# A change to a kernel

A Trainium2 kernel in Tile for eight cores. Each change is traced through the code before it is run; then its result is given, and at the end why.

## The inputs

From the reference program:

~~~python
kernel_name = 'mk_conv_seq_d2_conv_nchw512_ab2378'
~~~

The reference program's inputs, by name, type and shape, before any split over the cores:

~~~text
x: bfloat16 [8, 512, 32, 32]
L0_conv_norm_w: bfloat16 [512]
L0_conv_norm_b: bfloat16 [512]
L0_conv_qkv_w: bfloat16 [1536, 512]
L0_conv_qkv_b: bfloat16 [1536]
L0_conv_proj_w: bfloat16 [512, 512]
L0_conv_proj_b: bfloat16 [512]
L1_conv_gn_w: bfloat16 [512]
L1_conv_gn_b: bfloat16 [512]
L1_conv_proj_w: bfloat16 [1536, 512]
L1_conv_proj_b: bfloat16 [1536]
L1_conv_out_w: bfloat16 [512, 512]
L1_conv_out_b: bfloat16 [512]
~~~

## The kernel

This version passes the check below.

~~~python
import contextlib
from concourse import mybir
from concourse.libnrt import PhysicalAddress, get_dma_mask_from_physical, logical_to_physical_core_id
from concourse.masks import make_identity
BF = mybir.dt.bfloat16
F32 = mybir.dt.float32
ALU = mybir.AluOpType
ACT = mybir.ActivationFunctionType
ET = mybir.EngineType
EPS = 1e-5
SCALE = 0.125
def input_shard_spec():
    return {"x": (("core_a", "core_b", "hbm"), None, None, None)}
def kernel(tc, ins, outs):
    nc = tc.nc
    PE, DVE, POOL, SCA, SP = nc.tensor, nc.vector, nc.gpsimd, nc.scalar, nc.sync
    x_in = ins["x"].rearrange("b (k p) h w -> p (b k) (h w)", p=128)
    out_v = outs[0].rearrange("r (k p) h w -> p r k (h w)", p=128)
    with contextlib.ExitStack() as stack:
        const = stack.enter_context(tc.sbuf_pool(name="const", bufs=1))
        wts = stack.enter_context(tc.sbuf_pool(name="wts", bufs=1))
        act = stack.enter_context(tc.sbuf_pool(name="act", bufs=1))
        pp = stack.enter_context(tc.sbuf_pool(name="pp", bufs=8))
        sm = stack.enter_context(tc.sbuf_pool(name="sm", bufs=3))
        psS = stack.enter_context(tc.psum_pool(name="psS", bufs=2))
        psO = stack.enter_context(tc.psum_pool(name="psO", bufs=1))
        psM = stack.enter_context(tc.psum_pool(name="psM", bufs=2))
        manual = stack.enter_context(contextlib.ExitStack())
        manual.enter_context(tc.manual_schedule(engines={ET.PE}))
        def m_tile():
            return psM.tile([128, 512], F32, name="ps_m", tag="m")
        obank = [psO.tile([128, 2, 256], F32, name=f"obank{i}") for i in range(2)]
        def s_tile():
            return psS.tile([128, 2, 512], F32, name="ps_s", tag="s")
        ident = const.tile([128, 128], BF, name="ident")
        make_identity(nc, ident[:])
        warm = const.tile([128, 1], F32, name="warm")
        DVE.memset(warm[:], 0.0)
        SCA.activation(warm[:], warm[:], ACT.Exp)
        xs = [act.tile([128, 1024], BF, name=f"xs{k}") for k in range(4)]
        for k in range(4):
            SP.dma_start(out=xs[k][:], in_=x_in[:, k, :])
        wn = {}
        def load_w(L, eng):
            wq = ins["L0_conv_qkv_w"] if L == 0 else ins["L1_conv_proj_w"]
            wp = ins["L0_conv_proj_w"] if L == 0 else ins["L1_conv_out_w"]
            t = wts.tile([128, 4, 4, 512], BF, name=f"wn{L}", tag="big")
            wn[L] = t
            for s in (1, 0, 2, 3):
                if s == 3:
                    eng.dma_start(out=t[:, s], in_=wp.rearrange("(t p) c -> p t c", p=128))
                elif L == 0:
                    eng.dma_start(out=t[:, s], in_=wq[s * 512:(s + 1) * 512].rearrange("(t p) c -> p t c", p=128))
                else:
                    v = wq.rearrange("(t two s d) c -> two s d t c", two=2, s=3, d=64)
                    for two in range(2):
                        eng.dma_start(out=t[two * 64:(two + 1) * 64, s], in_=v[two, s])
        vec = const.tile([48, 128], BF, name="vec")
        def rows(name):
            return ins[name].rearrange("(t p) -> t p", p=128)
        SCA.dma_start(out=vec[0:4], in_=rows("L0_conv_norm_w"))
        SCA.dma_start(out=vec[4:8], in_=rows("L0_conv_norm_b"))
        SCA.dma_start(out=vec[8:20], in_=rows("L0_conv_qkv_b"))
        SCA.dma_start(out=vec[20:24], in_=rows("L0_conv_proj_b"))
        load_w(0, SP)
        POOL.dma_start(out=vec[24:28], in_=rows("L1_conv_gn_w"))
        POOL.dma_start(out=vec[28:32], in_=rows("L1_conv_gn_b"))
        pb = ins["L1_conv_proj_b"].rearrange("(t two s d) -> s t two d", two=2, s=3, d=64)
        for s in range(3):
            POOL.dma_start(out=vec[32 + 4 * s:36 + 4 * s].rearrange("t (two d) -> t two d", two=2), in_=pb[s])
        POOL.dma_start(out=vec[44:48], in_=rows("L1_conv_out_b"))
        def group_matrix(name, val):
            g = const.tile([128, 128], F32, name=name)
            POOL.memset(g[:], val)
            gv = g[:].rearrange("p (g e) -> p g e", e=16)
            POOL.affine_select(out=gv, in_=gv, compare_op=ALU.is_ge, fill=0.0, base=0,
                               pattern=[[-16, 8], [0, 16]], channel_multiplier=1)
            POOL.affine_select(out=gv, in_=gv, compare_op=ALU.is_ge, fill=0.0, base=15,
                               pattern=[[16, 8], [0, 16]], channel_multiplier=-1)
            return g
        G = group_matrix("G", 1.0 / 16.0)
        G34 = group_matrix("G34", 0.75 / 16.0)
        GS = group_matrix("GS", 1.0 / 16384.0)
        ones = const.tile([128, 1], BF, name="ones")
        POOL.memset(ones[:], 1.0)
        mhalf = const.tile([128, 4], F32, name="mhalf")
        POOL.memset(mhalf[:], -0.5)
        WT = {}
        for L in range(2):
            for s in range(4):
                WT[L, s] = wts.tile([128, 4, 512], BF, name=f"WT{L}_{s}")
        def w_transpose(L, s, half, evac, big):
            if big:
                pv = s_tile()[:].rearrange("p a b -> p (a b)").bitcast(BF)[:, 0:1024]
            else:
                pv = m_tile()[:].bitcast(BF)
            pv = pv.rearrange("p (k t o) -> p k t o", k=4, t=2)
            for t in range(2):
                for k in range(4):
                    PE.transpose(pv[:, k, t, :], wn[L][:, s, 2 * half + t, k * 128:(k + 1) * 128], ident[:])
            dst = WT[L, s][:, :, half * 256:(half + 1) * 256]
            src = pv.rearrange("p k t o -> p k (t o)")
            if evac == "act":
                SCA.copy(out=dst, in_=src)
            else:
                DVE.tensor_copy(out=dst, in_=src)
        vecT = const.tile([128, 48], F32, name="vecT")
        vecB = const.tile([128, 48], BF, name="vecB")
        biasT, biasB, bprime = {}, {}, {}
        for L in range(2):
            biasT[L] = const.tile([128, 12], F32, name=f"biasT{L}")
            biasB[L] = const.tile([128, 4], BF, name=f"biasB{L}")
            bprime[L] = const.tile([128, 4], F32, name=f"bprime{L}")
        def bias_block(L, ss):
            vo = 24 * L
            ps = m_tile()
            for s in ss:
                for o in range(4):
                    for k in range(4):
                        PE.matmul(ps[:, s * 4 + o:s * 4 + o + 1], WT[L, s][:, k, o * 128:(o + 1) * 128],
                                  vecB[:, vo + 4 + k:vo + 5 + k], start=(k == 0), stop=(k == 3))
                sl = slice(s * 4, s * 4 + 4)
                DVE.tensor_tensor(out=biasT[L][:, sl], in0=ps[:, sl], in1=vecT[:, vo + 8 + s * 4:vo + 12 + s * 4], op=ALU.add)
                if s == 2:
                    DVE.tensor_copy(out=biasB[L][:], in_=biasT[L][:, 8:12])
        def bprime_block(L):
            ps = m_tile()
            for o in range(4):
                for k in range(4):
                    PE.matmul(ps[:, o:o + 1], WT[L, 3][:, k, o * 128:(o + 1) * 128], biasB[L][:, k:k + 1],
                              start=(k == 0), stop=(k == 3))
            DVE.tensor_tensor(out=bprime[L][:], in0=ps[:, 0:4], in1=vecT[:, 24 * L + 20:24 * L + 24], op=ALU.add)
        def gn_scale(L, ps):
            gs = sm.tile([128, 4, 2], F32, name=f"gs{L}", tag="gs", bufs=1)
            DVE.tensor_copy(out=gs[:], in_=ps)
            va = sm.tile([128, 4], F32, name=f"va{L}", tag="va", bufs=1)
            DVE.tensor_tensor(out=va[:], in0=gs[:, :, 0], in1=gs[:, :, 0], op=ALU.mult)
            DVE.scalar_tensor_tensor(out=va[:], in0=gs[:, :, 1], scalar=EPS, in1=va[:], op0=ALU.add, op1=ALU.subtract)
            rs = sm.tile([128, 4], F32, name=f"rs{L}", tag="rs", bufs=1)
            POOL.tensor_tensor(out=rs[:], in0=va[:], in1=mhalf[:], op=ALU.pow)
            a = sm.tile([128, 4], F32, name=f"ga{L}", tag="ga", bufs=1)
            DVE.tensor_tensor(out=a[:], in0=rs[:], in1=vecT[:, 24 * L:24 * L + 4], op=ALU.mult)
            return gs, a
        def gn_apply(L, src, gs, a):
            hs = [act.tile([128, 1024], BF, name=f"h{L}_{k}", tag=f"h{k}") for k in range(4)]
            for half in range(2):
                sl = slice(half * 512, half * 512 + 512)
                for k in range(4):
                    DVE.tensor_scalar(out=hs[k][:, sl], in0=src[k][:, sl], scalar1=gs[:, k, 0:1], scalar2=a[:, k:k + 1],
                                      op0=ALU.subtract, op1=ALU.mult)
            return hs
        y1 = [act.tile([128, 1024], BF, name=f"y1_{k}") for k in range(4)]
        sqj = act.tile([128, 1024], BF, name="sqj")
        mv = sm.tile([128, 4, 2], F32, name="mv", tag="mv", bufs=1)
        m2 = sm.tile([128, 4], F32, name="m2", tag="m2", bufs=1)
        for k in (0, 2, 3):
            st = sm.tile([128, 2, 6], F32, name=f"st{k}", tag=f"st{k}", bufs=1)
            for half in range(2):
                DVE.bn_stats(out=st[:, half, :], in_=xs[k][:, half * 512:(half + 1) * 512])
            DVE.bn_aggr(out=mv[:, k, :], in_=st[:].rearrange("p a b -> p (a b)"))
        SCA.activation(sqj[:], xs[1][:], ACT.Copy, scale=1.0 / 1024.0, accum_out=mv[:, 1, 0:1])
        SCA.activation(sqj[:], xs[1][:], ACT.Square, scale=1.0 / 32.0, accum_out=mv[:, 1, 1:2])
        DVE.tensor_tensor(out=m2[:], in0=mv[:, :, 0], in1=mv[:, :, 0], op=ALU.mult)
        DVE.memset(m2[:, 1:2], 0.0)
        ps = m_tile()
        pvec = ps[:].bitcast(BF)[:, 0:48]
        PE.transpose(pvec, vec[:], ident[0:48, 0:48])
        DVE.tensor_copy(out=vecT[:], in_=pvec)
        DVE.tensor_copy(out=vecB[:], in_=pvec)
        w_transpose(0, 1, 0, "act", True)
        psg = m_tile()
        psgv = psg[:, 0:8].rearrange("p (k c) -> p k c", c=2)
        PE.matmul(psgv, G[:], mv[:], start=True, stop=False, skip_group_check=True)
        PE.matmul(psgv[:, :, 1], G[:], m2[:], start=False, stop=True, skip_group_check=True)
        gs0, a0 = gn_scale(0, psgv)
        w_transpose(0, 0, 0, "act", True)
        w_transpose(0, 1, 1, "act", True)
        w_transpose(0, 0, 1, "act", True)
        bias_block(0, (1, 0))
        st1 = [sm.tile([128, 3, 6], F32, name=f"st1_{k}", tag=f"st1_{k}", bufs=1) for k in range(4)]
        lastsum = sm.tile([128, 4, 2], F32, name="lastsum", tag="lastsum", bufs=1)
        ps1 = {}
        def gn1_partial():
            mv1 = sm.tile([128, 4, 2], F32, name="mv1", tag="mv1", bufs=1)
            for k in range(4):
                DVE.bn_aggr(out=mv1[:, k, :], in_=st1[k][:].rearrange("p a b -> p (a b)"))
            m21 = sm.tile([128, 4], F32, name="m21", tag="m21", bufs=1)
            DVE.tensor_tensor(out=m21[:], in0=mv1[:, :, 0], in1=mv1[:, :, 0], op=ALU.mult)
            DVE.tensor_tensor(out=mv1[:, :, 1], in0=m21[:], in1=mv1[:, :, 1], op=ALU.add)
            t = s_tile()
            ps1[0] = t[:, 0, 0:8].rearrange("p (k c) -> p k c", c=2)
            PE.matmul(ps1[0], G34[:], mv1[:], start=True, stop=False)
        def layer(L, h, order, plan, emit_out):
            vo = 24 * L
            qT = [act.tile([128, 1024], BF, name=f"qT{L}_{p}", tag=f"qT{p}") for p in range(4)]
            kT = [act.tile([128, 1024], BF, name=f"kT{L}_{p}", tag=f"kT{p}") for p in range(4)]
            V = {}
            for jp in range(4):
                for hh in range(2):
                    V[jp, hh] = act.tile([128, 2, 4, 64], BF, name=f"V{L}_{jp}_{hh}", tag=f"V{jp}_{hh}")
            def qk(s, p, half, eng="dve"):
                ps = m_tile()
                for k in range(4):
                    PE.matmul(ps[:], WT[L, s][:, k, p * 128:(p + 1) * 128], h[k][:, half * 512:(half + 1) * 512],
                              start=(k == 0), stop=(k == 3))
                dst = (qT if s == 0 else kT)[p][:, half * 512:(half + 1) * 512]
                bias = biasT[L][:, s * 4 + p:s * 4 + p + 1]
                if eng == "act":
                    SCA.activation(dst, ps[:], ACT.Identity, bias=bias)
                else:
                    DVE.tensor_scalar(out=dst, in0=ps[:], scalar1=bias, scalar2=None, op0=ALU.add)
            def vb(jp, hh):
                ps = m_tile()[:].rearrange("p (j c) -> p j c", j=2)
                for j2 in range(2):
                    jt = jp * 2 + j2
                    for k in range(4):
                        PE.matmul(ps[:, j2, :], h[k][:, jt * 128:(jt + 1) * 128], WT[L, 2][:, k, hh * 256:(hh + 1) * 256],
                                  start=(k == 0), stop=(k == 3))
                DVE.tensor_copy(out=V[jp, hh][:], in_=ps.rearrange("p j (h d) -> p j h d", d=64))
            OT = {}
            for iq in range(4):
                OT[iq] = act.tile([128, 4, 256], BF, name=f"OT{L}_{iq}", tag=f"OT{iq}")
            den = act.tile([128, 16, 4], F32, name=f"den{L}", tag=f"den{L}")
            def s_step(p, iq, jp):
                ps = s_tile()
                for j2 in range(2):
                    jt = jp * 2 + j2
                    for c in range(2):
                        for hd in range(2):
                            r = slice(hd * 64, hd * 64 + 64)
                            PE.matmul(ps[c * 64:c * 64 + 64, hd, j2 * 256:(j2 + 1) * 256],
                                      kT[p][r, jt * 128 + c * 64:jt * 128 + c * 64 + 64],
                                      qT[p][r, iq * 256:(iq + 1) * 256], start=True, stop=True)
                P = pp.tile([128, 2, 2, 256], BF, name="P", tag="P")
                SCA.activation(P[:].rearrange("p a b c -> p (a b c)"), ps[:].rearrange("p a b -> p (a b)"),
                               ACT.Exp, scale=SCALE)
                return P
            otiles, asum, tsum, rexp = {}, {}, {}, {}
            def fl(t):
                return t[:].rearrange("p a b c -> p (a b c)")
            def presum(u, jp, P, Pprev):
                last = (u == 15)
                if jp == 1:
                    a = sm.tile([128, 2, 2, 256], BF, name="a01", tag="a01", bufs=2)
                    (DVE if last else POOL).tensor_tensor(out=fl(a), in0=fl(Pprev), in1=fl(P), op=ALU.add)
                    asum[u] = a
                elif jp == 3:
                    b = sm.tile([128, 2, 2, 256], BF, name="a23", tag="a23", bufs=1)
                    DVE.tensor_tensor(out=fl(b), in0=fl(Pprev), in1=fl(P), op=ALU.add)
                    DVE.tensor_tensor(out=fl(asum[u]), in0=fl(asum[u]), in1=fl(b), op=ALU.add)
            def av_step(u, p, iq, jp, P):
                if jp == 0:
                    otiles[u] = (obank[0][:, u % 2, :], obank[1][:, u % 2, :])
                o = otiles[u]
                for j2 in range(2):
                    for half in range(2):
                        for hd in range(2):
                            hg = 2 * p + hd
                            r = slice(half * 64, half * 64 + 64)
                            PE.matmul(o[half][hd * 64:hd * 64 + 64], V[jp, hg // 4][r, j2, hg % 4, :],
                                      P[r, hd, j2, :], start=(jp == 0 and j2 == 0), stop=(jp == 3 and j2 == 1),
                                      skip_group_check=True)
                if jp == 3:
                    t = sm.tile([128, 256], F32, name="t", tag="t")
                    DVE.tensor_copy(out=t[:], in_=o[0])
                    DVE.tensor_tensor(out=t[:], in0=o[1], in1=t[:], op=ALU.add)
                    tsum[u] = t
            def den_block(u):
                ps = m_tile()
                a = asum.pop(u)
                for hd in range(2):
                    for it in range(2):
                        for j2 in range(2):
                            PE.matmul(ps[:, hd * 2 + it:hd * 2 + it + 1], a[:, hd, j2, it * 128:(it + 1) * 128], ones[:],
                                      start=(j2 == 0), stop=(j2 == 1))
                DVE.tensor_copy(out=den[:, u, :], in_=ps[:, 0:4])
                ri = sm.tile([128, 4], F32, name="ri", tag="ri")
                DVE.reciprocal(out=ri[:], in_=den[:, u, :])
                rb = sm.tile([128, 2, 2, 64], BF, name="rb", tag="rb")
                (DVE if u == 15 else POOL).tensor_copy(
                    out=rb[:], in_=ri[:].rearrange("p (h t) -> p t h", h=2).unsqueeze(3).broadcast_to([128, 2, 2, 64]))
                rexp[u] = rb
            def norm_block(u, p, iq):
                pv = m_tile()[:].bitcast(BF)[:, 0:256].rearrange("p (t c) -> p t c", t=2)
                rb = rexp.pop(u)
                for it in range(2):
                    PE.transpose(pv[:, it, :], rb[:, it].rearrange("p h d -> p (h d)"), ident[:])
                DVE.tensor_tensor(out=OT[iq][:, p, :], in0=pv.rearrange("p t c -> p (t c)"), in1=tsum.pop(u)[:], op=ALU.mult)
            def proj(iq, o2):
                ps = m_tile()[:].rearrange("p (o t) -> p o t", o=2)
                for oo in range(2):
                    o = o2 * 2 + oo
                    for k in range(4):
                        PE.matmul(ps[:, oo, :], WT[L, 3][:, k, o * 128:(o + 1) * 128], OT[iq][:, k, :],
                                  start=(k == 0), stop=(k == 3))
                for oo in range(2):
                    o = o2 * 2 + oo
                    emit_out(iq, o, ps[:, oo, :], bprime[L][:, o:o + 1])
            pend = {}
            def proj_begin(iq):
                ps = s_tile()[:].rearrange("p a (b t) -> p (a b) t", b=2)
                pend[iq] = ps
                for o in range(4):
                    for k in range(3):
                        PE.matmul(ps[:, o, :], WT[L, 3][:, k, o * 128:(o + 1) * 128], OT[iq][:, k, :],
                                  start=(k == 0 and o % 2 == 0), stop=False, skip_group_check=True)
            def proj_end(iq):
                ps = pend.pop(iq)
                for o in range(4):
                    PE.matmul(ps[:, o, :], WT[L, 3][:, 3, o * 128:(o + 1) * 128], OT[iq][:, 3, :], start=False,
                              stop=(o % 2 == 1), skip_group_check=True)
                for o in range(4):
                    emit_out(iq, o, ps[:, o, :], bprime[L][:, o:o + 1])
            env = dict(qk=qk, vb=vb, proj=proj, bprime=lambda: bprime_block(L), bias=lambda ss: bias_block(L, ss),
                       proj_begin=proj_begin, proj_end=proj_end)
            fill, tail = plan(env)
            qk(1, 0, 0)
            qk(0, 0, 0, "act")
            qk(1, 0, 1)
            qk(0, 0, 1, "act")
            steps = [(u, p, iq, jp) for u, (p, iq) in enumerate(order) for jp in range(4)]
            for u, (p, iq) in enumerate(order):
                if u < 15:
                    fill.setdefault(4 * u + 8, []).append(lambda u=u: den_block(u))
                    fill.setdefault(4 * u + 10, []).insert(0, lambda u=u, p=p, iq=iq: norm_block(u, p, iq))
            Ps = {}
            N = len(steps)
            for n in range(N + 4):
                if n < N:
                    u, p, iq, jp = steps[n]
                    Ps[n] = s_step(p, iq, jp)
                    presum(u, jp, Ps[n], Ps.get(n - 1))
                for f in fill.get(n, []):
                    f()
                if 0 <= n - 2 < N:
                    u, p, iq, jp = steps[n - 2]
                    av_step(u, p, iq, jp, Ps[n - 2])
            den_block(15)
            for f in tail[0]:
                f()
            norm_block(15, *order[15])
            for f in tail[1]:
                f()
        def mk(env, L):
            fill = {}
            def at(n, f, *a):
                fill.setdefault(n, []).append(lambda: f(*a))
            qk, vb = env["qk"], env["vb"]
            at(0, w_transpose, L, 2, 0, "act", False)
            at(0, vb, 0, 0)
            at(1, vb, 1, 0)
            at(2, w_transpose, L, 2, 1, "dve", False)
            at(2, vb, 2, 0)
            at(3, vb, 3, 0)
            at(4, env["bias"], (2,))
            for i, a in enumerate([(1, 1, 0), (0, 1, 0), (1, 1, 1), (0, 1, 1)]):
                at((6, 8, 10, 12)[i], qk, *a)
            for half in range(2):
                at(14 + 2 * half, w_transpose, L, 3, half, "dve", False)
            at(18, env["bprime"])
            seq = [(vb, 0, 1), (qk, 1, 2, 0), (qk, 0, 2, 0), (vb, 1, 1), (qk, 1, 2, 1), (vb, 2, 1), (vb, 3, 1), (qk, 0, 2, 1)]
            for i, (f, *a) in enumerate(seq):
                at((16, 18, 20, 22, 24, 26, 28, 30)[i], f, *a)
            for i, a in enumerate([(1, 3, 0), (0, 3, 0), (1, 3, 1), (0, 3, 1)]):
                at((32, 34, 36, 38)[i], qk, *a)
            for iq, n in ((0, 52), (1, 56)):
                at(n, env["proj"], iq, 0)
                at(n + 2, env["proj"], iq, 1)
            return fill, at
        order = [(0, i) for i in range(4)] + [(1, i) for i in range(4)] + \
                [(2, 0), (2, 1), (3, 0), (3, 1), (2, 2), (3, 2), (2, 3), (3, 3)]
        def out0(iq, o, ps, bias):
            sl = slice(iq * 256, (iq + 1) * 256)
            if iq < 3:
                DVE.scalar_tensor_tensor(out=y1[o][:, sl], in0=ps, scalar=bias, in1=xs[o][:, sl], op0=ALU.add, op1=ALU.add)
                DVE.bn_stats(out=st1[o][:, iq, :], in_=y1[o][:, sl])
            else:
                DVE.scalar_tensor_tensor(out=y1[o][:, sl], in0=ps, scalar=bias, in1=xs[o][:, sl], op0=ALU.add, op1=ALU.add,
                                         accum_out=lastsum[:, o, 0:1])
                SCA.activation(sqj[:, 0:256], y1[o][:, sl], ACT.Square, accum_out=lastsum[:, o, 1:2])
        def plan0(env):
            fill, at = mk(env, 0)
            at(20, lambda: load_w(1, SP))
            for i, (w, half) in enumerate([(1, 0), (1, 1), (0, 0), (0, 1)]):
                at((40, 42, 44, 46)[i], w_transpose, 1, w, half, "dve", False)
            at(64, env["proj"], 2, 0)
            at(64, env["proj"], 2, 1)
            tail = [[lambda: env["proj_begin"](3)], [lambda: env["proj_end"](3)]]
            return fill, tail
        h0 = gn_apply(0, xs, gs0, a0)
        layer(0, h0, order, plan0, out0)
        gn1_partial()
        PE.matmul(ps1[0], GS[:], lastsum[:], start=False, stop=True)
        gs1, a1 = gn_scale(1, ps1[0])
        bias_block(1, (1, 0))
        h1 = gn_apply(1, y1, gs1, a1)
        yo = [act.tile([128, 4, 256], BF, name=f"yo{iq}") for iq in range(4)]
        every = []
        for c in range(4):
            if c < 3:
                every.append(act.tile([128, 8, 1024], BF, name=f"every{c}"))
            else:
                every.append(wts.tile([128, 8, 1024], BF, name=f"every{c}", tag="big"))
        def out1(iq, o, ps, bias):
            DVE.scalar_tensor_tensor(out=yo[iq][:, o, :], in0=ps, scalar=bias, in1=y1[o][:, iq * 256:(iq + 1) * 256],
                                     op0=ALU.add, op1=ALU.add)
        def plan1(env):
            fill, at = mk(env, 1)
            at(64, env["proj"], 2, 0)
            at(64, env["proj"], 2, 1)
            return fill, [[lambda: env["proj_begin"](3)], [lambda: env["proj_end"](3)]]
        layer(1, h1, order, plan1, out1)
        manual.close()
        def flat(t):
            return t[:].rearrange("p k t -> p (k t)")
        with tc.collective(replica_groups=[list(range(8))], shared_outs=[e[:] for e in every], sems=4) as cc:
            for arm in tc.SwitchCoreId([ET.Pool, ET.SP], n=512):
                r = arm.logical % 8
                base = arm.logical - r
                ph = [logical_to_physical_core_id(base + i, arm.node_id_4, trn_type="TRN2") for i in range(8)]
                masks = [get_dma_mask_from_physical(ph[i], ph[0]) for i in range(8)]
                dst = PhysicalAddress.from_phys(ph[0], node_id=arm.node_id_4)
                for c in range(4):
                    if r != 0:
                        cc.remote_dma(every[c][:, r, :], flat(yo[c]), remote_sem=cc.sems[c], pid=dst.pnc,
                                      routing_id=dst.rid, dma_engine_mask=masks[r])
                    else:
                        if c == 0:
                            cc.wait_entry_barrier(synchronizes=[e[:] for e in every])
                        cc.wait_inc(cc.sems[c], sum(bin(masks[i]).count("1") for i in range(1, 8)), acquire=[every[c][:]])
                        sl = slice(c * 256, (c + 1) * 256)
                        SP.dma_start(out=out_v[:, 0, :, sl], in_=yo[c][:])
                        for k in range(4):
                            SP.dma_start(out=out_v[:, 1:8, k, sl], in_=every[c][:, 1:8, k * 256:(k + 1) * 256])
~~~

## The check

Each version is built for the chip and then run in the instruction-level simulator with its race detector on. The run must end, and the outputs must be finite and agree with the reference within bounds. A version can fail by a data race, a semaphore race, a deadlock, NaN or inf, wrong values, a read of memory that it has not written, or a refusal by the build. The simulator fills memory that was never written with NaN and refuses most reads of bytes that still belong to an earlier tile. Tile gives a tile its slot at its first write; tiles of one tag take their slots in the order in which the code first writes them, while other ready work may be reordered; a deadlock over slots is found when the kernel is built. The race detector takes semaphore waits and drains, with what follows from them, as order. Queue order serves between TensorE's matmuls and transposes, except in the row-tile case below; on another engine it does not order a compute instruction's write after an earlier compute instruction's read, whatever the distance. It also counts as data races, when nothing orders them, two engines on one PSUM bank and 32-partition quadrant, reads included; two matmuls from different row tiles of one tiling mode into one bank and quadrant; and two Pool instructions in which different Q7 cores both read or both write the same 16 partitions, the cores being counted from each operand's start partition. A wait on an engine's compute instruction covers its earlier compute instructions. Most reads of SBUF or PSUM bytes last written under another tensor's name are refused, padding included.

## Change 1, to the kernel above

~~~diff
--- before.py
+++ after.py
@@ -29,7 +29,7 @@
         manual.enter_context(tc.manual_schedule(engines={ET.PE}))
         def m_tile():
             return psM.tile([128, 512], F32, name="ps_m", tag="m")
-        obank = [psO.tile([128, 2, 256], F32, name=f"obank{i}") for i in range(2)]
+        obank = [psO.tile([128, 256], F32, name=f"obank{i}") for i in range(2)]
         def s_tile():
             return psS.tile([128, 2, 512], F32, name="ps_s", tag="s")
         ident = const.tile([128, 128], BF, name="ident")
@@ -177,6 +177,8 @@
         w_transpose(0, 1, 1, "act", True)
         w_transpose(0, 0, 1, "act", True)
         bias_block(0, (1, 0))
+        w_transpose(0, 2, 0, "act", True)
+        w_transpose(0, 2, 1, "act", True)
         st1 = [sm.tile([128, 3, 6], F32, name=f"st1_{k}", tag=f"st1_{k}", bufs=1) for k in range(4)]
         lastsum = sm.tile([128, 4, 2], F32, name="lastsum", tag="lastsum", bufs=1)
         ps1 = {}
@@ -250,7 +252,7 @@
                     DVE.tensor_tensor(out=fl(asum[u]), in0=fl(asum[u]), in1=fl(b), op=ALU.add)
             def av_step(u, p, iq, jp, P):
                 if jp == 0:
-                    otiles[u] = (obank[0][:, u % 2, :], obank[1][:, u % 2, :])
+                    otiles[u] = (obank[0][:], obank[1][:])
                 o = otiles[u]
                 for j2 in range(2):
                     for half in range(2):
@@ -322,19 +324,22 @@
             for u, (p, iq) in enumerate(order):
                 if u < 15:
                     fill.setdefault(4 * u + 8, []).append(lambda u=u: den_block(u))
-                    fill.setdefault(4 * u + 10, []).insert(0, lambda u=u, p=p, iq=iq: norm_block(u, p, iq))
+                    fill.setdefault(4 * u + 12, []).insert(0, lambda u=u, p=p, iq=iq: norm_block(u, p, iq))
             Ps = {}
             N = len(steps)
             for n in range(N + 4):
                 if n < N:
                     u, p, iq, jp = steps[n]
                     Ps[n] = s_step(p, iq, jp)
-                    presum(u, jp, Ps[n], Ps.get(n - 1))
+                    if jp == 1:
+                        presum(u, jp, Ps[n], Ps[n - 1])
                 for f in fill.get(n, []):
                     f()
                 if 0 <= n - 2 < N:
                     u, p, iq, jp = steps[n - 2]
                     av_step(u, p, iq, jp, Ps[n - 2])
+                    if jp == 3:
+                        presum(u, jp, Ps[n - 2], Ps[n - 3])
             den_block(15)
             for f in tail[0]:
                 f()
@@ -346,26 +351,15 @@
             def at(n, f, *a):
                 fill.setdefault(n, []).append(lambda: f(*a))
             qk, vb = env["qk"], env["vb"]
-            at(0, w_transpose, L, 2, 0, "act", False)
-            at(0, vb, 0, 0)
-            at(1, vb, 1, 0)
-            at(2, w_transpose, L, 2, 1, "dve", False)
-            at(2, vb, 2, 0)
-            at(3, vb, 3, 0)
-            at(4, env["bias"], (2,))
-            for i, a in enumerate([(1, 1, 0), (0, 1, 0), (1, 1, 1), (0, 1, 1)]):
-                at((6, 8, 10, 12)[i], qk, *a)
-            for half in range(2):
-                at(14 + 2 * half, w_transpose, L, 3, half, "dve", False)
-            at(18, env["bprime"])
-            seq = [(vb, 0, 1), (qk, 1, 2, 0), (qk, 0, 2, 0), (vb, 1, 1), (qk, 1, 2, 1), (vb, 2, 1), (vb, 3, 1), (qk, 0, 2, 1)]
-            for i, (f, *a) in enumerate(seq):
-                at((16, 18, 20, 22, 24, 26, 28, 30)[i], f, *a)
-            for i, a in enumerate([(1, 3, 0), (0, 3, 0), (1, 3, 1), (0, 3, 1)]):
-                at((32, 34, 36, 38)[i], qk, *a)
-            for iq, n in ((0, 52), (1, 56)):
-                at(n, env["proj"], iq, 0)
-                at(n + 2, env["proj"], iq, 1)
+            for jp in range(4):
+                at(jp, vb, jp, 0)
+            T = [(6, qk, 1, 1, 0), (6, qk, 0, 1, 0), (8, env["bias"], (2,)), (10, qk, 1, 1, 1), (10, qk, 0, 1, 1),
+                 (12, vb, 0, 1), (14, w_transpose, L, 3, 0, "dve", False), (14, vb, 1, 1), (16, vb, 2, 1),
+                 (18, w_transpose, L, 3, 1, "dve", False), (18, vb, 3, 1), (20, env["bprime"]), (20, qk, 1, 2, 0), (22, qk, 0, 2, 0),
+                 (22, qk, 1, 2, 1), (26, qk, 0, 2, 1), (28, qk, 1, 3, 0), (30, qk, 0, 3, 0), (30, qk, 1, 3, 1), (34, qk, 0, 3, 1),
+                 (54, env["proj"], 0, 0), (56, env["proj"], 0, 1), (58, env["proj"], 1, 0), (60, env["proj"], 1, 1)]
+            for n, f, *a in T:
+                at(n, f, *a)
             return fill, at
         order = [(0, i) for i in range(4)] + [(1, i) for i in range(4)] + \
                 [(2, 0), (2, 1), (3, 0), (3, 1), (2, 2), (3, 2), (2, 3), (3, 3)]
@@ -381,8 +375,8 @@
         def plan0(env):
             fill, at = mk(env, 0)
             at(20, lambda: load_w(1, SP))
-            for i, (w, half) in enumerate([(1, 0), (1, 1), (0, 0), (0, 1)]):
-                at((40, 42, 44, 46)[i], w_transpose, 1, w, half, "dve", False)
+            for i, (w, half) in enumerate([(1, 0), (1, 1), (0, 0), (0, 1), (2, 0), (2, 1)]):
+                at((38, 40, 42, 46, 48, 50)[i], w_transpose, 1, w, half, "dve", False)
             at(64, env["proj"], 2, 0)
             at(64, env["proj"], 2, 1)
             tail = [[lambda: env["proj_begin"](3)], [lambda: env["proj_end"](3)]]
~~~

### Trace

1. The diff, in order.
 - `obank`: two psO tiles become `[128, 256]` F32 and lose the `u % 2` index.
 - After `bias_block(0, (1, 0))`: two `w_transpose(0, 2, half, "act", True)` using psS tag `s`, writing `WT[0, 2]`.
 - `av_step`: `otiles[u]` is now the whole of both banks.
 - `norm_block(u)`: key moves from `4 * u + 10` to `4 * u + 12`.
 - `presum` for jp 3 moves behind the `av_step` of step n-2; only jp 1 stays at n.
 - `mk`: a new table of fill positions, without the layer's own `w_transpose` of s = 2.
 - `plan0`: transposes for layer 1 at 38 to 50, with s = 2 added.

2. `obank`. A `[128, 256]` F32 tile is 1 KiB per partition and is padded to one bank, so PSUM stays 4 (psS) + 2 (psO) + 2 (psM) = 8 banks. Does unit u+1 overwrite sums not yet read? The jp 0 matmuls of u+1 come after `DVE.tensor_copy(out=t[:], in_=o[0])` and the add of `o[1]` in program order, on the same tile, so Tile makes PE wait for both. Those two DVE reads depend only on unit u's finished matmuls and a slot of `t`, so no cycle forms. `start` at jp 0, j2 0 clears bits per bank and quadrant. hd 0 takes partitions 0-63 and hd 1 takes 64-127, so neither clears the other. half 0 and half 1, which are different row tiles, write different banks. This closes.

3. Early `w_transpose(0, 2, ...)`. `wn[0][:, 2]` is loaded by `load_w(0, SP)` before it. `big` takes a psS tile, viewed as 1024 BF columns, i.e. 2 KiB, one bank. The evacuation is `SCA.copy` from PSUM to SBUF, legal for ScalarE. The s slots are released by that copy, and no other psS tile is open then. `WT[0, 2]` is read first by `vb` at n = 0, later in order. Both halves are written, 0-255 and 256-511.

4. `presum`. For unit u, jp 1 sits at n = 4u+1 and writes a01. The jp 3 call now runs at n = 4u+5 with `Ps[n - 2]` = step 4u+3 and `Ps[n - 3]` = step 4u+2, the right pair. P has 8 slots; at n = 4u+5 the newest is 4u+5 and the oldest needed is 4u+2, four tiles. a01 has 2 slots: units u and u+1 are open from 4u+5, `den_block(u)` at 4u+8 frees one, and u+2 writes at 4u+9. Unit 15: jp 3 at n = 65, inside `range(N + 4)`; `den_block(15)` follows the loop. It closes with room.

5. `t`, `rb` and `ri` slots under the later norm. `t` of u is written at 4u+5 and freed by norm at 4u+12; u+1 writes at 4u+9 and u+2 at 4u+13. Two are open against three slots. `rb` of u comes at 4u+8; at 4u+12 `insert(0, ...)` puts norm(u) ahead of den(u+1), so one is open. No slot cycle.

6. The table in `mk`, by deadline.
 - `vb(jp, 0)` at n = jp, first AV use at n = jp+2.
 - p = 1 starts at step 16; its four `qk` end at 10.
 - p = 2 starts at 32; its `qk` end at 26. `V[jp, 1]` is first used at n = 34 and written by 18.
 - p = 3 starts at unit 10, step 40; its `qk` end at 34.
 - bias(2) at 8 precedes bprime at 20; `WT[L, 3]` is complete at 18.
 - `load_w(1, SP)` at 20 takes the tag `big` slot after the last read of `wn[0]` at 18.
 - `WT[1, 2]` is made at 48 and 50 of layer 0, before layer 1 reads it.
 All of these hold.

7. Projections against the new norm keys. Unit 10, (3, 0), is normalised at 52 and proj 0 is at 54 and 56. Unit 11, (3, 1), is at 56, and proj 1 is at 58 and 60. Unit 13, (3, 2), has key 64 and is inserted in front of both `proj` calls at 64. Good so far.

8. The last trips of the norm loop. `if u < 15` lets u = 14 through: den(14) goes to key 64 and norm(14) to 4·14 + 12 = 68. Does the loop reach 68? `N = len(steps)` is 64 and `for n in range(N + 4)` runs 0 to 67. `fill.get(n, [])` is the only consumer of `fill`. With the old key, 66, it ran; key 68 is never fetched. After the loop only `den_block(15)`, `tail[0]`, `norm_block(15, *order[15])` and `tail[1]` run. So `norm_block(14, 2, 3)` is never called, in either layer.

9. What that leaves unwritten. `order[14]` is (2, 3), and only `norm_block` writes `OT[iq][:, p, :]`. `OT[3][:, 2, :]` therefore has no writer. In `plan0` the tail calls `proj_begin(3)`, whose loop `for k in range(3)` issues a matmul with moving operand `OT[iq][:, k, :]`; at k = 2 it reads `OT[3][:, 2, :]`, 256 BF columns, 512 bytes per partition. The tile was allocated by its other writes, p = 0 and 1, so the read builds against a live tile. Tag `OT3` is used for nothing else before layer 1, so those bytes have never been written in layer 0 and are NaN in the simulator.

10. Could anything earlier stop it? The unused `rexp[14]` and `tsum[14]` are merely left unread; their slots release after their own accessors. No build refusal or PSUM conflict was found in steps 2 to 7.

11. Forecast. The certain fault on every schedule is the dropped norm of unit 14: layer 0's `proj_begin(3)` reads a never-written quarter of `OT[3]`. NaN in y1 and the outputs would be its consequence; the cause, and the first event, is the read itself. The single-buffered banks and the moved presum close.

Verdict before the run: it reads memory that it has not written, or goes out of bounds (chance of passing: 3 in 100).

### Result

The version read memory that it had not written, or went out of bounds.

~~~text
concourse.bass_interp.WorkerFailure: Worker process crashed during simulation: 1 (exit code 1), 2 (exit code 1), 3 (exit code 1), 4 (exit code 1), 5 (exit code 1), 6 (exit code 1), 7 (exit code 1), 8 (exit code 1)
Worker 1 raised RuntimeError: Attempt to read data for sbuf tensor OT0_3_356 (id: 77) accessed memory that's uninitialized
(The other workers' errors are in this exception's `raised`, and on stderr.)
~~~

## Trying a fix

Steps 8 and 9 found this fault. The refused tensor `OT0_3_356` (id 77) is layer 0's `OT[3]`, whose p = 2 quarter loses its only writer at key 68. The repair can make the loop reach that key, which also keeps the new `4 * u + 12` spacing.

~~~diff
--- before.py
+++ after.py
@@ -328,5 +328,5 @@
             Ps = {}
             N = len(steps)
-            for n in range(N + 4):
+            for n in range(N + 5):
                 if n < N:
                     u, p, iq, jp = steps[n]
~~~

Trip 68 has no S step and no AV step, so it only runs `norm_block(14, 2, 3)`, four trips after `den_block(14)` and before `proj_begin(3)`, in both layers. Key 68 is the largest in use. At 65 to 68 only units 14 and 15 hold `t`, against three slots, and one m tile is added before the tail. The remaining risk is a race or a wrong value that the early stop hid in the single-buffered banks or layer 1. Chance of passing: 90 in 100.

The patched version passed the check.

The pass confirms that the dropped norm was the only fault the check finds here; it does not separately prove the single-buffered banks, the moved `presum` or the new table, and the patched version was not run on a chip. The patch cures the fault, since unit 14's data is really produced in both layers. It gives up no part of the change. A direct call of `norm_block(14, *order[14])` before `tail[0]` would also do.

## Why change 1 failed

The rule comes from the code: `fill.get(n, [])` inside the step loop is the only consumer of `fill`, so an entry whose key lies past the last trip is lost without an error. Before the change the last norm filed there, unit 14's, had key 66, below the last trip, 67.

The code settles that a chip would be harmed: the projection would multiply whatever those bytes held and lose unit 14's heads.

The trace in hindsight. Steps 8 and 9 decided it, and both hold. The message settles that the build and the earlier steps of layer 0 let the run reach this read. The pass of the patched version, with the banks, `presum` and the table left as the change made them, supports the closures in steps 2 to 7 for the check, not for a chip.

To carry over. When work is filed in a dictionary by step number and its key is shifted, compute the largest key filed, here that of unit 14, and compare it with the last trip of the loop that fetches entries.
